# A change to a kernel

A Trainium2 kernel in raw Bass. Each change is traced through the code before it is run; then its result is given, and at the end why.

## The inputs

From the reference program:

~~~python
kernel_name = 'mk_decoder_preln_d1_seqx_r4_e2fa70'
~~~

The reference program's inputs, by name, type and shape:

~~~text
x: float32 [32, 128, 512]
ctx_512: float32 [32, 128, 128]
L0_attn_Wr: float32 [512, 512]
L0_attn_br: float32 [512]
L0_attn_Wk: float32 [512, 512]
L0_attn_bk: float32 [512]
L0_attn_Wv: float32 [512, 512]
L0_attn_bv: float32 [512]
L0_attn_Wg: float32 [512, 512]
L0_attn_bg: float32 [512]
L0_attn_Wo: float32 [512, 512]
L0_attn_bo: float32 [512]
L0_attn_ln_g: float32 [512]
L0_attn_ln_b: float32 [512]
L0_attn_maa_k: float32 [512]
L0_attn_maa_v: float32 [512]
L0_attn_maa_r: float32 [512]
L0_attn_maa_g: float32 [512]
L0_attn_time_decay: float32 [32]
L0_attn_time_faaaa: float32 [32]
L0_ffn_ln_w: float32 [512]
L0_ffn_ln_b: float32 [512]
L0_ffn_W1: float32 [2048, 512]
L0_ffn_b1: float32 [2048]
L0_ffn_W2: float32 [512, 2048]
L0_ffn_b2: float32 [512]
~~~

## The kernel

This version passes the check below. Parts that the changes do not touch are left out, as marked.

~~~python
from contextlib import ExitStack
import numpy as np
import concourse.bass as bass
# ... lines 4 to 10 stand in the diff
ACT = mybir.ActivationFunctionType
AX_X = mybir.AxisListType.X
P = 128
NSEQ = 32
T = 128
C = 512
KT = C // P
H = 32
D = C // H
NKV = 8
GQ = H // NKV
FF = 4 * C
FT = FF // P
# ... lines 24 to 26 left out
PIECES = 16
BLK = 32
EPS = 1e-5
# ... lines 30 to 39 stand in the diff
COLUMNS = ("bv", "bk", "br", "bg", "ln_g", "ln_b", "maa_v", "maa_k", "maa_r", "maa_g")
ROWS = ("bo", "ffn_ln_w", "ffn_ln_b", "b2")
def build(nc, x, ctx_in, weights, w12, columns, rows, heads, b1, masks_in, out):
    with ExitStack() as ctx:
        def sb(name, shape, dtype=F32):
            return ctx.enter_context(nc.sbuf_tensor(name, shape, dtype))
        named = {}
        def sem(name):
            if name not in named:
                named[name] = ctx.enter_context(nc.semaphore(name))
            return named[name]
        rt = ctx.enter_context(nc.psum_tensor("rt", [P, 4 * 512], F32))
        bank_a, bank_b, bank_o, bank_y = (ctx.enter_context(nc.psum_tensor(f"bank_{k}", [P, 512], F32)) for k in "aboy")
        def rtb(g):
            return rt[:, g * 512:(g + 1) * 512]
        wt = {k: sb(f"w_{k}", [P, KT, C]) for k in R_WEIGHTS}
        w1q = sb("w1q", [P, FT, KT, P], BF16)
        w2q = sb("w2q", [P, FT, C], BF16)
# ... lines 58 to 63 left out
        row = {k: sb(f"r_{k}", [P, C]) for k in ROWS}
        bv_row = sb("bv_row", [P, C])
# ... lines 66 to 72 left out
        b1row = sb("b1row", [P, FF])
        xin = [sb(f"xin{i}", [P, C]) for i in range(3)]
# ... lines 75 to 77 left out
        rstd = {k: sb(f"rstd_{k}", [P, 1]) for k in "qxfg"}
# ... lines 79 to 92 left out
        x1 = [sb(f"x1_{i}", [P, C]) for i in range(2)]
# ... lines 94 to 105 left out
        rden = sb("rden", [P, H])
# ... lines 107 to 125 stand in the diff
        atts = [att[:, :, :, :, :],
# ... lines 127 to 136 stand in the diff
            return ap.bitcast(U16).rearrange("p (b two) -> p b two", two=2)[:, :, 1]
        def squares_of(ap):
            return ap.rearrange("p g m k t -> p (g m) k t")
        def by_kind(ap):
            return ap.rearrange("p (k t) -> p k t", k=3).unsqueeze(1).to_broadcast([P, 8, 3, HALF])
        def by_head(ap, i):
            return ap[:, 24 * i:24 * i + 24].rearrange("p (q k) -> p q k", k=3).unsqueeze(3).to_broadcast([P, 8, 3, HALF])
        def per_col(ap):
            return ap.unsqueeze(2).to_broadcast([P, KT, T])
        block = ctx.enter_context(nc.Block())
        @block.sync
        def _(e):
            once = {"masks": (masks[:, :], masks_in), "columns": (all_columns[:, :, :], columns),
                    "heads": (per_head[:, :], heads), "Wv": (wv_rows, weights["Wv"]), "b1": (b1row[:, :], b1)}
            for k in R_WEIGHTS[1:]:
                once[k] = (wt[k][:, :, :], weights[k])
            def load(name):
                dst, src = once[name]
                e.dma_start(dst, src).then_inc(sem(f"sp_{name}"), 16)
            def load_row(k):
# ... lines 157 to 164 stand in the diff
                load_x(n)
# ... lines 166 to 190 left out
            def sums_gathered(n, i, src):
                if n:
                    e.wait_ge(sem("pe_dT"), n)
                e.dma_start(oden[D * i:D * i + D, :], src[D:P:32, :, :].rearrange("g j t -> g (j t)")).then_inc(sem(f"sp_oden{i}"), 16)
# ... lines 195 to 208 left out
            def w12_turned(n):
                e.wait_ge(sem("dve_w_q"), n + 1)
                k, half = n // 2 % 4, n % 2
                if n < 8:
                    dst = w1q[:, 4 * k + 2 * half:4 * k + 2 * half + 2, :, :].rearrange("p m k n -> p (m k) n")
                else:
                    dst = w2q[:, 8 * half:8 * half + 8, k * P:(k + 1) * P]
                e.dma_start(dst, wq[n % 2], transpose=True).then_inc(sem(f"sp_wT{n % 2}"), 16)
            def hidden_turned(n):
# ... lines 218 to 221 left out
                e.dma_start(hqT[:, :, :], h_bf, transpose=True).then_inc(sem("sp_hqT"), 16)
            def gelu_turned(n, i):
# ... lines 224 to 230 stand in the diff
                e.dma_start(out[n], x2[n % 3][:, :]).then_inc(sem(f"sp_out{n % 3}"), 16)
# ... lines 232 to 252 left out
            load_row("ffn_ln_b")
# ... lines 254 to 258 left out
            load("b1")
# ... lines 260 to 262 left out
            load_row("b2")
# ... lines 264 to 633 left out
        def _(e):
# ... lines 635 to 639 left out
            def centre_values():
# ... lines 641 to 643 left out
                for f in range(KT):
                    for c in range(KT):
                        at = f * C + c * P
                        e.matmul(rtb(c)[:, f * P:(f + 1) * P], wv_rows[:, at:at + P], centre[:, :], start=True, stop=True)
                    done = e.matmul(bank_y[:, f * P:(f + 1) * P], col["bv"][:, f:f + 1].to_broadcast([P, P]), centre[:, :],
# ... lines 649 to 658 left out
            def project(name, n, bank, mixed_by):
# ... lines 660 to 662 left out
                for m in range(KT):
                    for c in range(KT):
                        done = e.matmul(bank[:, m * T:(m + 1) * T], wt[f"W{name}"][:, c, m * P:(m + 1) * P],
# ... lines 666 to 683 left out
            def values_r(n, i):
# ... lines 685 to 689 left out
                for mm in range(2):
                    m = 2 * i + mm
                    for g in range(4):
                        done = e.matmul(bank_y[32 * g:32 * g + 32, m * T:m * T + HALF], vp[:, 4 * m + g, :],
                                        atts[i][:, g, mm, 0, :], start=True, stop=True)
                    for a in range(2):
                        for g in range(4):
                            at = a * H * D + 2 * D * (4 * m + g)
                            done = e.matmul(bank_y[32 * g:32 * g + 32, m * T + HALF:(m + 1) * T], vz[:, at:at + 2 * D],
# ... lines 699 to 752 left out
            def up(n, j, bank):
                e.wait_ge(sem("sp_hqT"), 16 * (n + 1))
                if n == 0:
                    for k in (2 * j, 2 * j + 1):
                        e.wait_ge(sem(f"sp_wT{k % 2}"), turned(k))
# ... lines 758 to 761 left out
            def down(n, i):
                e.wait_ge(sem(f"sp_gqT{i}"), 16 * (n + 1))
                if n == 0:
                    e.wait_ge(sem(f"sp_wT{i}"), turned(14 + i))
# ... lines 766 to 1803 left out
        def _(e):
            def norm_stats(name, src):
                e.bn_stats(stats[name][:, :], src).then_inc(sem(f"dve_mv_{name}"), 1)
            def norm_mv(name, n):
# ... lines 1808 to 1812 left out
                if name != "g":
                    e.wait_ge(sem(f"dve_mv_{name}"), 3 * n + 2)
                    e.tensor_scalar(shift[name][:, 0:1], mv[name][:, 0:1], -1.0, None,
                                    ALU.mult).then_inc(sem(f"dve_mv_{name}"), 1)
# ... lines 1817 to 1822 left out
            def stats_f(n):
                e.wait_ge(sem("pool_x2"), n + 1)
                norm_stats("f", x2[n % 3][:, :])
            def stats_g(n):
                e.wait_ge(sem("act_a"), n + 1)
                norm_stats("g", a_bf[n % 2][:, :])
            def differences(n):
                e.wait_ge(sem("act_xT"), n + 1)
                e.tensor_tensor(xx[:, :, :], xT[:, :, 0:T], xT[:, :, 1:T + 1], ALU.subtract).then_inc(sem("dve_xx"), 1)
            def mixed(n, name):
# ... lines 1833 to 1835 left out
                for c in range(KT):
                    done = e.scalar_tensor_tensor(mix[name][:, c, :], xx[:, c, :], col[f"maa_{name}"][:, c:c + 1],
                                                  xT[:, c, 1:T + 1], ALU.mult, ALU.add)
                done.then_inc(sem(f"dve_mix{name}"), 1)
            def spread_v(n):
# ... lines 1841 to 1847 left out
                e.tensor_tensor(
                    vz[:, :].rearrange("p (b n) -> p b n", b=2)[:, :, 0:H * D].rearrange("p b (a c) -> p a b c", c=2 * D)[:, :, :, 0:D],
                    bank_a[:, :].rearrange("p (a b d) -> p a b d", b=2, d=D),
                    bv_row[:, :].rearrange("p (a b d) -> p a b d", b=2, d=D), ALU.add).then_inc(sem("dve_vz"), 1)
            def decayed(n, i):
# ... lines 1853 to 1857 left out
                e.tensor_tensor(atts[i].rearrange("p g m k t -> p g (m k t)"),
                                rt[:, :].rearrange("p (g n) -> p g n", g=4)[:, :, 0:6 * HALF],
                                wm[:, i, :, :, :, :].rearrange("p g m k t -> p g (m k t)"), ALU.mult).then_inc(sem(f"dve_Ra{i}"), 1)
            def gate(n):
                e.wait_ge(sem("act_gt"), n + 1)
                e.wait_ge(sem("act_gh"), n + 1)
                e.scalar_tensor_tensor(gt[:, :, :], gt[:, :, :], 1.0, gh[:, :, :], ALU.add,
                                       ALU.mult).then_inc(sem("dve_gate"), 1)
            def scaled_y(n):
                e.wait_ge(sem("pool_rsG"), n + 1)
                e.tensor_tensor(yT[:, :, :], heads4(bank_y[:, :]), gt[:, :, :], ALU.mult).then_inc(sem("dve_yz"), 1)
            def gated_y(n):
                e.wait_ge(sem("dve_yz"), n + 1)
                e.tensor_tensor(yT[:, :, :], yT[:, :, :], gh[:, :, :], ALU.add).then_inc(sem("dve_yT"), 1)
            def first_sum(n):
# ... lines 1873 to 1876 left out
                e.tensor_tensor(x1[n % 2][:, :], bank_y[:, :], xin[n % 3][:, :], ALU.add).then_inc(sem("dve_x1"), 1)
            def maxima(n, i):
# ... lines 1879 to 1881 left out
                e.tensor_reduce(negm[:, 0:H].rearrange("p (g a j) -> p g j a", g=4, a=2)[:, :, 2 * i:2 * i + 2, :],
                                rt[:, :].rearrange("p (g j a s) -> p g j a s", g=4, j=2, a=2), AX_X, ALU.max,
# ... lines 1884 to 1890 left out
            def normalise_o(n):
# ... lines 1892 to 1895 left out
                e.tensor_tensor(x2[n % 3][:, :].rearrange("p (h j d) -> p h j d", h=NKV, d=D),
                                bank_o[:, :].rearrange("p (j h d) -> p h j d", j=GQ, d=D),
                                rden[:, :].rearrange("p (h j) -> p h j", j=GQ).unsqueeze(3).to_broadcast([P, NKV, GQ, D]),
                                ALU.mult).then_inc(sem("dve_nm"), 1)
            def weighted(n):
                e.wait_ge(sem("dve_mv_g"), 2 * n + 2)
                if n == 0:
                    e.wait_ge(sem("sp_rows"), 16 * 4)
                    e.wait_ge(sem("sp_wT1"), turned(15))
                e.scalar_tensor_tensor(hw[:, :], a_bf[n % 2][:, :], mv["g"][:, 0:1], row["ffn_ln_w"][:, :],
                                       ALU.subtract, ALU.mult).then_inc(sem("dve_hchain"), 1)
            def hidden(n):
                e.wait_ge(sem("dve_hchain"), 6 * n + 1)
                e.wait_ge(sem("act_rs_g"), 2 * n + 2)
                if n:
# ... lines 1911 to 1944 stand in the diff
                if j >= 2:
                    e.wait_ge(sem(f"act_ge{j - 2}"), n + 1)
                elif n:
# ... lines 1948 to 1996 stand in the diff
                e.tensor_tensor(squares_of(wm[:, i, :, :, :, :]), by_kind(minus_dist), by_head(rate, i), ALU.mult).then_inc(sem(f"dve_distance{i}"), 1)
            def bonus_added(i):
                e.wait_ge(sem(f"act_wm{i}"), 1)
                e.wait_ge(sem("pool_diagonal"), i + 1)
                half = wm[:, i, :, :, :, :].rearrange("p g m k t -> p (g m k t)")
                e.tensor_tensor(half, half, att[:, :, :, :, :].rearrange("p g m k t -> p (g m k t)"), ALU.add).then_inc(sem("dve_wm"), 1)
            def halves():
                e.wait_ge(sem("sp_columns"), 16)
                e.wait_ge(sem("sp_masks"), 16)
                e.tensor_scalar(half_bg[:, :], col["bg"], 0.5, None, ALU.mult)
                e.tensor_scalar(half_ln[:, 0, :], col["ln_g"], 0.5, None, ALU.mult)
                e.tensor_scalar(half_ln[:, 1, :], col["ln_b"], 0.5, None, ALU.mult).then_inc(sem("dve_columns"), 1)
# ... lines 2009 to 2108 left out
            hidden(0)
# ... lines 2110 to 2115 stand in the diff
            norm_mv("q", 4)
# ... lines 2117 to 2144 left out
            hidden_pow2(1)
# ... lines 2146 to 2151 stand in the diff
            gelu_pow2(0, 1)
# ... lines 2153 to 2190 left out
            hidden_max(2)
# ... lines 2192 to 2197 stand in the diff
            stats_x(4)
# ... lines 2199 to 2232 left out
            hidden_pow2(3)
# ... lines 2234 to 2239 stand in the diff
            gelu_round(2, 1)
# ... lines 2241 to 2274 left out
            hidden_pow2(4)
# ... lines 2276 to 2281 stand in the diff
            norm_mv("q", 8)
# ... lines 2283 to 2315 left out
            hidden(5)
# ... lines 2317 to 2322 stand in the diff
            spread_v(8)
# ... lines 2324 to 2358 left out
            hidden(6)
# ... lines 2360 to 2365 stand in the diff
            gelu_round(5, 1)
# ... lines 2367 to 2399 left out
            hidden(7)
# ... lines 2401 to 2406 stand in the diff
            gelu_quantised(6, 0)
# ... lines 2408 to 2443 left out
            hidden(8)
# ... lines 2445 to 2450 stand in the diff
            spread_v(11)
# ... lines 2452 to 2486 left out
            hidden_max(9)
# ... lines 2488 to 2493 stand in the diff
            gelu_pow2(8, 1)
# ... lines 2495 to 2529 left out
            hidden(10)
# ... lines 2531 to 2536 stand in the diff
            scaled_y(12)
# ... lines 2538 to 2572 left out
            hidden_max(11)
# ... lines 2574 to 2579 stand in the diff
            scaled_y(13)
# ... lines 2581 to 2615 left out
            hidden(12)
# ... lines 2617 to 2622 stand in the diff
            spread_v(15)
# ... lines 2624 to 2658 left out
            mixed(16, "v")
# ... lines 2660 to 2665 stand in the diff
            scaled_y(15)
# ... lines 2667 to 2701 left out
            hidden(14)
# ... lines 2703 to 2708 stand in the diff
            spread_v(17)
# ... lines 2710 to 2744 left out
            hidden(15)
# ... lines 2746 to 2751 stand in the diff
            gated_y(17)
# ... lines 2753 to 2788 left out
# ... lines 2789 to 2794 stand in the diff
# ... lines 2795 to 2831 left out
# ... lines 2832 to 2837 stand in the diff
# ... lines 2838 to 2874 left out
# ... lines 2875 to 2880 stand in the diff
# ... lines 2881 to 2917 left out
# ... lines 2918 to 2923 stand in the diff
# ... lines 2924 to 2960 left out
# ... lines 2961 to 2966 stand in the diff
# ... lines 2967 to 3004 left out
# ... lines 3005 to 3010 stand in the diff
# ... lines 3011 to 3046 left out
# ... lines 3047 to 3052 stand in the diff
# ... lines 3053 to 3086 left out
            hidden(23)
# ... lines 3088 to 3093 stand in the diff
            gelu_quantised(22, 0)
# ... lines 3095 to 3133 left out
            hidden(24)
# ... lines 3135 to 3140 stand in the diff
            first_sum(26)
# ... lines 3142 to 3181 left out
            hidden_max(25)
# ... lines 3183 to 3188 stand in the diff
            gelu_quantised(24, 1)
# ... lines 3190 to 3221 left out
            hidden_pow2(26)
# ... lines 3223 to 3228 stand in the diff
            gelu_round(25, 1)
# ... lines 3230 to 3264 left out
            gelu_max(26, 1)
# ... lines 3266 to 3271 stand in the diff
            norm_mv("q", 31)
# ... lines 3273 to 3308 left out
            hidden_pow2(28)
# ... lines 3310 to 3315 stand in the diff
            stats_x(30)
# ... lines 3317 to 3345 left out
            scaled_y(31)
# ... lines 3347 to 3352 stand in the diff
            norm_mv("x", 31)
# ... lines 3354 to 3378 left out
            hidden(30)
# ... lines 3380 to 3385 stand in the diff
            up_out(30, 0, bank_a)
# ... lines 3387 to 3398 left out
            hidden(31)
# ... lines 3400 to 3405 stand in the diff
            gelu_quantised(30, 0)
# ... lines 3407 to 3426 left out
        def _(e):
# ... lines 3428 to 3434 left out
            def rstd_exp(name, n):
                per = 2 if name == "g" else 3
                e.wait_ge(sem(f"act_rs_{name}"), per * n + 1)
                e.activation(rstd[name][:, :], logv[name][:, :], ACT.Exp, scale=-0.5).then_inc(sem(f"act_rs_{name}"), 1)
                if name != "g":
                    e.wait_ge(sem(f"dve_mv_{name}"), 3 * n + 3)
                    e.wait_ge(sem(f"act_rs_{name}"), 3 * n + 2)
                    e.activation(shift[name][:, 1:2], shift[name][:, 0:1], ACT.Copy,
                                 scale=rstd[name][:, 0:1]).then_inc(sem(f"act_rs_{name}"), 1)
            def normalise_q(n):
# ... lines 3445 to 3448 left out
                e.activation(xn, xin[n % 3][:, :], ACT.Identity, bias=shift["q"][:, 1:2],
                             scale=rstd["q"][:, 0:1]).then_inc(sem("act_xn"), 1)
            def normalise_x(n):
# ... lines 3452 to 3454 left out
                e.activation(xq[:, :, :].rearrange("p j (h d) -> p j h d", d=D),
                             x1[n % 2][:, :].rearrange("p (h j d) -> p j h d", j=GQ, d=D), ACT.Identity,
                             bias=shift["x"][:, 1:2], scale=rstd["x"][:, 0:1]).then_inc(sem("act_xq"), 1)
            def normalise_f(n):
                e.wait_ge(sem("act_rs_f"), 3 * n + 3)
                if n >= 2:
                    e.wait_ge(sem("dve_res"), n - 1)
                e.activation(a_bf[n % 2][:, :], x2[n % 3][:, :], ACT.Identity, bias=shift["f"][:, 1:2],
                             scale=rstd["f"][:, 0:1]).then_inc(sem("act_a"), 1)
# ... lines 3464 to 3471 left out
            def x_turned(n):
# ... lines 3473 to 3476 left out
                e.activation(xT[:, :, 1:T + 1], heads4(bank_o[:, :]), ACT.Copy).then_inc(sem("act_xT"), 1)
# ... lines 3478 to 3486 left out
            def gate_tanh(n):
# ... lines 3488 to 3490 left out
                for m in range(KT):
                    done = e.activation(gt[:, m, :], bank_b[:, m * T:(m + 1) * T], ACT.Tanh,
                                        bias=half_bg[:, m:m + 1], scale=0.5)
# ... lines 3494 to 3502 left out
            def squares(n):
# ... lines 3504 to 3506 left out
                e.activation(yT[:, :, :], heads4(bank_y[:, :]), ACT.Square).then_inc(sem("act_sq"), 1)
# ... lines 3508 to 3511 left out
            def head_rstd(n):
                e.wait_ge(sem("act_expv"), 2 * n + 1)
                e.activation(yT[:, :, :], yT[:, :, :], ACT.Exp, scale=-0.5).then_inc(sem("act_expv"), 1)
            def queries_x(n):
# ... lines 3516 to 3520 left out
                e.activation(qdense[:, :, :], heads4(rtb(0)), ACT.Copy).then_inc(sem("act_qdense"), 1)
            def maxima_turned(n):
# ... lines 3523 to 3525 left out
                e.activation(negT[:, :], bank_o[0:H, 0:T], ACT.Copy).then_inc(sem("act_neg"), 1)
            def weights_x(n, i):
# ... lines 3528 to 3532 left out
                e.activation(pT[:, :, :].rearrange("p g n -> p (g n)"), rt[:, :], ACT.Exp,
                             scale=float(D) ** -0.5).then_inc(sem(f"act_ex{i}"), 1)
            def out_even(n):
# ... lines 3536 to 3540 left out
                e.activation(odense[:, :, :], heads4(bank_o[:, :]), ACT.Copy).then_inc(sem("act_oT0"), 1)
            def out_odd(n):
# ... lines 3543 to 3546 left out
                e.activation(oT[:, :, :], heads4(bank_o[:, :]), ACT.Copy).then_inc(sem("act_oT1"), 1)
            def values_copied(n):
# ... lines 3549 to 3552 left out
                e.activation(vp[0:HALF, :, :], vz[0:HALF, 0:H * D].rearrange("p (q c) -> p q c", q=PAIRS),
                             ACT.Copy).then_inc(sem("act_vp"), 1)
            def gelu(n, j):
                e.wait_ge(sem(f"dve_ze{j}"), n + 1)
# ... lines 3557 to 3571 stand in the diff
                e.activation(bv_row[:, :], bank_y[:, :], ACT.Copy).then_inc(sem("act_Wv"), 1)
# ... lines 3573 to 4743 left out
        def _(e):
            def mixed(n, name):
# ... lines 4746 to 4748 left out
                for c in range(KT):
                    done = e.tensor_scalar(mix[name][:, c, :], xx[:, c, :], col[f"maa_{name}"][:, c:c + 1], 1.0,
                                           ALU.mult, ALU.mult)
                done.then_inc(sem(f"pool_part{name}"), 1)
                e.wait_ge(sem(f"pool_part{name}"), n + 1)
                e.tensor_tensor(mix[name][:, :, :], mix[name][:, :, :], xT[:, :, 1:T + 1],
                                ALU.add).then_inc(sem(f"pool_mix{name}"), 1)
            def by_parity(n):
# ... lines 4757 to 4762 left out
                e.tensor_scalar(rz[:, :, 0:2, :], rT[:, :, :].rearrange("p k (e t) -> p k e t", e=2), parity[:, 0:1], 1.0,
                                ALU.mult, ALU.mult)
                e.tensor_scalar(rz[:, :, 2, :], rT[:, :, HALF:T], parity[:, 1:2], 1.0, ALU.mult, ALU.mult)
                e.tensor_scalar(rz[:, :, 3, :], rT[:, :, 0:HALF], parity[:, 1:2], 1.0, ALU.mult,
                                ALU.mult).then_inc(sem("pool_rz"), 1)
            def with_bias(n):
# ... lines 4769 to 4772 left out
                e.tensor_tensor(xin[n % 3][:, :], xin[n % 3][:, :], row["bo"][:, :], ALU.add).then_inc(sem("pool_xb"), 1)
            def gate_parts(n):
                e.wait_ge(sem("dve_gate"), n + 1)
                e.tensor_tensor(gh[:, :, :], gt[:, :, :], per_col(half_ln[:, 1, :]), ALU.mult).then_inc(sem("pool_G2"), 1)
                e.wait_ge(sem("pool_G2"), n + 1)
                e.tensor_tensor(gt[:, :, :], gt[:, :, :], per_col(half_ln[:, 0, :]), ALU.mult).then_inc(sem("pool_G1"), 1)
            def gate_rstd(n):
                e.wait_ge(sem("act_expv"), 2 * n + 2)
                e.wait_ge(sem("pool_G1"), n + 1)
                e.tensor_tensor(gt[:, :, :], gt[:, :, :], yT[:, :, :], ALU.mult).then_inc(sem("pool_rsG"), 1)
            def second_sum(n):
# ... lines 4784 to 4800 stand in the diff
                else:
                    e.wait_ge(sem("sp_masks"), 16)
                    e.wait_ge(sem("sp_heads"), 16)
                e.tensor_tensor(squares_of(att[:, :, :, :, :]), by_kind(on_diagonal), by_head(bonus, i), ALU.mult).then_inc(sem("pool_diagonal"), 1)
            def zeros():
                e.memset(vz[:, :], 0.0)
                e.memset(xT[:, :, 0:1], 0.0)
# ... lines 4808 to 4813 stand in the diff
                e.wait_ge(sem("dve_columns"), 1)
# ... lines 4815 to 4850 left out
# ... lines 4851 to 4856 stand in the diff
# ... lines 4857 to 5153 left out
def constants():
    s, t = np.arange(P)[:, None], np.arange(T)[None, :]
    head = np.arange(P) // D
    distance = np.where(s < t, s + 1 - t, -NEVER)
    kinds = [np.concatenate([distance[:HALF, :HALF]] * 2)] + [distance[:, HALF:]] * 2
    diagonals = [np.concatenate([np.eye(HALF)] * 2)] + [np.eye(P)[:, HALF:]] * 2
    return np.concatenate([
        np.eye(P),
        (head[:, None] == head[None, :]) / D,
        np.eye(P) - (head[:, None] == head[None, :]) / D,
        *kinds, *diagonals,
        head[:, None] % 2 == np.arange(2),
    ], 1).astype(np.float32)
def kernel(**inputs):
# ... lines 5168 to 5171 left out
    def give(name, a):
        arrays[name] = np.ascontiguousarray(a)
        return nc.dram_tensor(name, arrays[name].shape, mybir.dt.from_np(arrays[name].dtype),
                              kind="ExternalInput").ap()
    get = lambda k: np.asarray(inputs[k])
    x = give("x", get("x"))
    heads_of = np.zeros((NSEQ, T, NKV, 2 * D), np.float32)
    heads_of[..., :D] = get("ctx_512").reshape(NSEQ, T, NKV, D)
    heads_of[..., D] = 1.0
    turned = heads_of.reshape(NSEQ, T, 4, 2, 2 * D).transpose(0, 2, 4, 3, 1)
    alone = np.zeros((NSEQ, 4, 2, D, 2, T), np.float32)
    for a in range(2):
        alone[:, :, a, :, a, :] = turned[:, :, :D, a, :]
# ... lines 5185 to 5192 stand in the diff
    rows = {k: give(f"row_{k}", get(v).reshape(1, C)).to_broadcast([P, C]) for k, v in names.items()}
    pairs = np.arange(H).reshape(2, 2, 4, 2).transpose(0, 2, 1, 3).reshape(PAIRS, 2)
# ... lines 5195 to 5201 stand in the diff
    result = run_bass_kernel_spmd(nc, [arrays], core_ids=[0])
    return result.results[0]["out"]
~~~

## The check

Each version is built for the chip and then run in the instruction-level simulator with its race detector on. The run must end, and the outputs must be finite and agree with the reference within bounds. A version can fail by a data race, a semaphore race, a deadlock, NaN or inf, wrong values, a read of memory that it has not written, or a refusal by the build. The simulator fills memory that was never written with NaN and refuses most reads of bytes that still belong to an earlier tile.

## Change 1, to the kernel above

~~~diff
--- before.py
+++ after.py
@@ -4,7 +4,7 @@
 from concourse import mybir
 F32 = mybir.dt.float32
 BF16 = mybir.dt.bfloat16
-FP16 = mybir.dt.float16
+I16 = mybir.dt.int16
 U16 = mybir.dt.uint16
 I8 = mybir.dt.int8
 ALU = mybir.AluOpType
@@ -30,10 +30,9 @@
 EPS_HEAD = 64e-5
 LEAST_RATE, MOST_RATE, NEVER = 1e-12, 1e4, 1e16
 EXP_BITS = 0x7F80
-LEAST_HALF = 0x0080
-TO_INT = 5 * 0x0080
-TOP = 127.0 / 32.0
-MAGIC16 = 48.0
+LEAST = 2.0 ** -126
+STEPS, MOST = 32.0, 127.0
+UNSCALE = 2.0 ** -20
 TABLE_EXP = "natural_log_exp_and_others"
 TABLE_GELU = "gelu_apprx_tanh_and_others"
 R_WEIGHTS = ("Wv", "Wk", "Wr", "Wg", "Wo")
@@ -107,19 +106,21 @@
         x2 = [sb(f"x2_{i}", [P, C]) for i in range(3)]
         a_bf = [sb(f"a{i}", [P, C], BF16) for i in range(2)]
         hw = sb("hw", [P, C])
-        hz = sb("hz", [P, 2 * C], BF16)
-        h_bf = hz[:, 0:C]
-        h_int = hw[:, 0:C // 4].bitcast(I8)
-        z_bf = [hz[:, C:2 * C], sb("z_bf", [P, C], BF16)[:, :]]
-        o_bf = sb("o_bf", [P, C], BF16)
+        hz = sb("hz", [P, 2 * C + C // BLK], BF16)
+        h_bf, h_all, z_even = hz[:, 0:C], hz[:, 0:C + C // BLK], hz[:, C + C // BLK:]
+        zo = sb("zo", [P, 2 * C], BF16)
+        z_bf, o_bf = [z_even, zo[:, 0:C]], zo[:, C:2 * C]
         hqT = sb("hqT", [P, KT, T], BF16)
-        gmem = sb("gmem", [P, FF])
-        g_bf = gmem[:, 0:FF // 2].bitcast(BF16)
-        gqT = gmem[:, FF // 2:FF].bitcast(BF16).rearrange("p (t n) -> p t n", t=FT)
-        wst = [gmem[:, i * (FF // 2):(i + 1) * (FF // 2)] for i in range(2)]
-        w_int = [w[:, 0:FF // 8].bitcast(I8) for w in wst]
-        wq = [hz[:, :], hw[:, :].bitcast(BF16)]
-        sizes = (("h", 16), ("g0", 32), ("g1", 32), ("w0", 32), ("w1", 32))
+        FH, FA = FF // 2, FF // 2 + FF // 2 // BLK
+        gmem = sb("gmem", [P, 2 * FA])
+        g_all = [gmem[:, i * FA // 2:(i + 1) * FA // 2].bitcast(BF16) for i in range(2)]
+        g_bf = [g[:, 0:FH] for g in g_all]
+        gqT = gmem[:, FA:FA + FH].bitcast(BF16).rearrange("p (t n) -> p t n", t=FT)
+        w_all = [gmem[:, i * FA:(i + 1) * FA] for i in range(2)]
+        wst = [w[:, 0:FH] for w in w_all]
+        w_int = [t[:, :].bitcast(I16) for t in (x2[2], zo)]
+        wq = [hz[:, 0:2 * C], hw[:, :].bitcast(BF16)]
+        sizes = (("h", 16), ("g0", 32), ("g1", 32))
         amax = {k: sb(f"amax_{k}", [P, n]) for k, n in sizes}
         unit, pow2 = ({k: sb(f"{name}_{k}", [P, n], BF16) for k, n in sizes} for name in ("unit", "pow2"))
         wv_rows = pT[:, :, :].rearrange("p g n -> p (g n)")
@@ -127,10 +128,20 @@
                 wv_rows[:, 0:24 * HALF].rearrange("p (g m k t) -> p g m k t", g=4, m=2, k=3)]
         def turned(n):
             return 16 * (n // 2 + 1)
-        def blocks(ap):
-            return ap.rearrange("p (b k) -> p b k", k=BLK)
+        def steps(ap, nb):
+            return ap.rearrange("p (k b) -> p k b", b=nb)
+        def blocks(ap, nb):
+            return ap.rearrange("p (k b) -> p b k", b=nb)
         def per_block(ap, nb):
-            return ap[:, 0:nb].unsqueeze(2).to_broadcast([P, nb, BLK])
+            return ap[:, 0:nb].unsqueeze(1).to_broadcast([P, BLK, nb])
+        def pieces_out(n):
+            if n < 8:
+                return wq[n % 2].rearrange("p (m k b) -> p k m b", m=2, b=C // BLK)
+            return steps(wq[n % 2], 32)
+        def pieces_in(n, ap):
+            if n < 8:
+                return ap.rearrange("p k (m b) -> p k m b", m=2)
+            return ap
         def heads4(ap):
             return ap.rearrange("p (h t) -> p h t", h=4)
         def upper(ap):
@@ -157,8 +168,8 @@
                 e.dma_start(row[k][:, :], rows[k]).then_inc(sem("sp_rows"), 16)
             def load_w12(n):
                 if n >= 2:
-                    e.wait_ge(sem("dve_w_q"), n - 1)
-                e.dma_start(wst[n % 2], w12[n // 2, :, n % 2 * (FF // 2):(n % 2 + 1) * (FF // 2)]).then_inc(sem(f"sp_w{n % 2}"), 16)
+                    e.wait_ge(sem("act_w_int"), n - 1)
+                e.dma_start(wst[n % 2], w12[n // 2, :, n % 2 * FH:(n % 2 + 1) * FH]).then_inc(sem(f"sp_w{n % 2}"), 16)
             def next_x(n):
                 if n >= 3:
                     e.wait_ge(sem("dve_x1"), n - 2)
@@ -224,7 +235,7 @@
                 e.wait_ge(sem(f"dve_gq{i}"), n + 1)
                 if n:
                     e.wait_ge(sem(f"pe_down{i}"), n)
-                e.dma_start(gqT[:, 8 * i:8 * i + 8, :], g_bf[:, 2 * C * i:2 * C * (i + 1)],
+                e.dma_start(gqT[:, 8 * i:8 * i + 8, :], g_bf[i],
                             transpose=True).then_inc(sem(f"sp_gqT{i}"), 16)
             def store(n):
                 e.wait_ge(sem("pool_y"), n + 1)
@@ -1911,34 +1922,38 @@
                     e.wait_ge(sem("sp_hqT"), 16 * n)
                 else:
                     e.wait_ge(sem("sp_wT0"), turned(14))
-                e.scalar_tensor_tensor(h_bf, hw[:, :], rstd["g"][:, 0:1], row["ffn_ln_b"][:, :],
-                                       ALU.mult, ALU.add).then_inc(sem("dve_hchain"), 1)
-            def block_max(key, src, after, n, name):
+                by_block = "p (b k) -> p b k"
+                e.scalar_tensor_tensor(blocks(h_bf, 16), hw[:, :].rearrange(by_block, b=16), rstd["g"][:, 0:1],
+                                       row["ffn_ln_b"][:, :].rearrange(by_block, b=16), ALU.mult,
+                                       ALU.add).then_inc(sem("dve_hchain"), 1)
+            def block_max(key, src, nb, after, n, name):
                 e.wait_ge(sem(after), n)
-                e.tensor_reduce(amax[key][:, :], blocks(src), AX_X, ALU.max,
+                e.tensor_reduce(amax[key][:, 0:nb], blocks(src, nb), AX_X, ALU.max,
                                 apply_absolute_value=True).then_inc(sem(name), 1)
-            def block_floor(key, name, n, steps):
-                e.wait_ge(sem(name), n)
-                e.tensor_scalar(upper(amax[key][:, :]), upper(amax[key][:, :]), LEAST_HALF + steps, steps,
-                                ALU.max, ALU.subtract).then_inc(sem(name), 1)
             def block_pow2(key, name, n):
                 e.wait_ge(sem(name), n)
                 bits = upper(amax[key][:, :])
                 e.tensor_scalar(pow2[key][:, :].bitcast(U16), bits, EXP_BITS, None, ALU.bitwise_and)
                 return e.tensor_scalar(unit[key][:, :].bitcast(U16), bits, EXP_BITS, EXP_BITS,
                                        ALU.bitwise_and, ALU.bitwise_xor)
+            def to_steps(half):
+                return e.tensor_scalar(half.bitcast(I16), half, STEPS, MOST, ALU.mult, ALU.min)
             def hidden_max(n):
-                block_max("h", h_bf, "dve_hchain", 6 * n + 2, "dve_hchain")
+                if n == 0:
+                    e.wait_ge(sem("pool_floors"), 1)
+                block_max("h", h_all, 16, "dve_hchain", 6 * n + 2, "dve_hchain")
             def hidden_pow2(n):
-                block_floor("h", "dve_hchain", 6 * n + 3, TO_INT)
-                block_pow2("h", "dve_hchain", 6 * n + 4).then_inc(sem("dve_hchain"), 1)
+                block_pow2("h", "dve_hchain", 6 * n + 3).then_inc(sem("dve_hchain"), 1)
             def hidden_scale(n):
+                e.wait_ge(sem("dve_hchain"), 6 * n + 4)
+                e.tensor_tensor(steps(h_bf, 16), steps(h_bf, 16), per_block(unit["h"], 16),
+                                ALU.mult).then_inc(sem("dve_hchain"), 1)
+            def hidden_round(n):
                 e.wait_ge(sem("dve_hchain"), 6 * n + 5)
-                e.tensor_tensor(blocks(h_int), blocks(h_bf), per_block(unit["h"], 16),
-                                ALU.mult).then_inc(sem("dve_hchain"), 1)
+                to_steps(h_bf).then_inc(sem("dve_hchain"), 1)
             def hidden_quantised(n):
                 e.wait_ge(sem("dve_hchain"), 6 * n + 6)
-                e.tensor_tensor(blocks(h_bf), blocks(h_int), per_block(pow2["h"], 16),
+                e.tensor_tensor(steps(h_bf, 16), steps(h_bf.bitcast(I16), 16), per_block(pow2["h"], 16),
                                 ALU.mult).then_inc(sem("dve_hq"), 1)
             def up_out(n, j, bank):
                 e.wait_ge(sem(f"pe_z{j}"), n + 1)
@@ -1948,49 +1963,46 @@
                     e.wait_ge(sem(f"act_ge{j + 2}"), n)
                 else:
                     e.wait_ge(sem("sp_b1"), 16)
-                e.scalar_tensor_tensor(z_bf[j % 2], bank[:, :], 0.25, b1row[:, j * C:(j + 1) * C], ALU.mult,
+                e.scalar_tensor_tensor(z_bf[j % 2], bank[:, :], UNSCALE, b1row[:, j * C:(j + 1) * C], ALU.mult,
                                        ALU.add).then_inc(sem(f"dve_ze{j}"), 1)
             def gelu_max(n, i):
                 e.wait_ge(sem(f"act_ge{2 * i}"), n + 1)
-                block_max(f"g{i}", g_bf[:, 2 * C * i:2 * C * (i + 1)], f"act_ge{2 * i + 1}", n + 1, f"dve_gchain{i}")
+                if n == 0:
+                    e.wait_ge(sem("pool_floors"), 1)
+                block_max(f"g{i}", g_all[i], 32, f"act_ge{2 * i + 1}", n + 1, f"dve_gchain{i}")
             def gelu_pow2(n, i):
-                block_floor(f"g{i}", f"dve_gchain{i}", 4 * n + 1, 0)
-                block_pow2(f"g{i}", f"dve_gchain{i}", 4 * n + 2).then_inc(sem(f"dve_gchain{i}"), 1)
+                block_pow2(f"g{i}", f"dve_gchain{i}", 3 * n + 1).then_inc(sem(f"dve_gchain{i}"), 1)
             def gelu_round(n, i):
-                half = g_bf[:, 2 * C * i:2 * C * (i + 1)]
                 e.wait_ge(sem(f"pool_gsc{i}"), n + 1)
-                e.tensor_scalar(half.bitcast(FP16), half, TOP, MAGIC16, ALU.min, ALU.add).then_inc(sem(f"dve_gchain{i}"), 1)
+                to_steps(g_bf[i]).then_inc(sem(f"dve_gchain{i}"), 1)
             def gelu_quantised(n, i):
-                half = g_bf[:, 2 * C * i:2 * C * (i + 1)]
-                e.wait_ge(sem(f"dve_gchain{i}"), 4 * n + 4)
-                e.scalar_tensor_tensor(blocks(half), blocks(half.bitcast(FP16)), MAGIC16, per_block(pow2[f"g{i}"], 32),
-                                       ALU.subtract, ALU.mult).then_inc(sem(f"dve_gq{i}"), 1)
+                e.wait_ge(sem(f"dve_gchain{i}"), 3 * n + 3)
+                e.tensor_tensor(steps(g_bf[i], 32), steps(g_bf[i].bitcast(I16), 32), per_block(pow2[f"g{i}"], 32),
+                                ALU.mult).then_inc(sem(f"dve_gq{i}"), 1)
             def second_out(n):
                 e.wait_ge(sem("pe_down1"), n + 1)
                 if n:
                     e.wait_ge(sem("dve_res"), n)
                     e.wait_ge(sem("pool_y"), n)
-                e.scalar_tensor_tensor(o_bf[:, :], bank_y[:, :], 0.25, row["b2"][:, :], ALU.mult,
+                e.scalar_tensor_tensor(o_bf, bank_y[:, :], UNSCALE, row["b2"][:, :], ALU.mult,
                                        ALU.add).then_inc(sem("dve_o"), 1)
             def residual(n):
                 e.wait_ge(sem("dve_o"), n + 1)
                 if n:
                     e.wait_ge(sem("pool_y"), n)
-                e.tensor_tensor(o_bf[:, :], a_bf[n % 2][:, :], o_bf[:, :], ALU.add).then_inc(sem("dve_res"), 1)
+                e.tensor_tensor(o_bf, a_bf[n % 2][:, :], o_bf, ALU.add).then_inc(sem("dve_res"), 1)
             def w12_scale(n):
-                key = f"w{n % 2}"
+                key = f"g{n % 2}"
                 e.wait_ge(sem(f"sp_w{n % 2}"), 16 * (n // 2 + 1))
-                e.tensor_reduce(amax[key][:, :], blocks(wst[n % 2]), AX_X, ALU.max,
+                e.tensor_reduce(amax[key][:, :], blocks(w_all[n % 2], 32), AX_X, ALU.max,
                                 apply_absolute_value=True).then_inc(sem("dve_wchain"), 1)
-                block_floor(key, "dve_wchain", 2 * n + 1, TO_INT)
-                block_pow2(key, "dve_wchain", 2 * n + 2).then_inc(sem("dve_w_pow2"), 1)
+                block_pow2(key, "dve_wchain", n + 1).then_inc(sem("dve_w_pow2"), 1)
             def w12_quantise(n):
-                key = f"w{n % 2}"
                 e.wait_ge(sem("act_w_int"), n + 1)
                 if n >= 2:
                     e.wait_ge(sem(f"sp_wT{n % 2}"), turned(n - 2))
-                e.tensor_tensor(blocks(wq[n % 2]), blocks(w_int[n % 2]), per_block(pow2[key], 32),
-                                ALU.mult).then_inc(sem("dve_w_q"), 1)
+                e.tensor_tensor(pieces_out(n), pieces_in(n, steps(w_int[n % 2], 32)),
+                                pieces_in(n, per_block(pow2[f"g{n % 2}"], 32)), ALU.mult).then_inc(sem("dve_w_q"), 1)
             def distances(i):
                 e.wait_ge(sem("dve_rate"), 1)
                 e.wait_ge(sem("sp_masks"), 16)
@@ -2110,6 +2122,7 @@
             hidden_max(0)
             hidden_pow2(0)
             hidden_scale(0)
+            hidden_round(0)
             hidden_quantised(0)
             spread_v(3)
             first_sum(2)
@@ -2146,6 +2159,7 @@
             gelu_round(0, 0)
             scaled_y(3)
             hidden_scale(1)
+            hidden_round(1)
             gelu_quantised(0, 0)
             hidden_quantised(1)
             gated_y(3)
@@ -2192,6 +2206,7 @@
             hidden_pow2(2)
             gelu_max(1, 1)
             hidden_scale(2)
+            hidden_round(2)
             hidden_quantised(2)
             gelu_pow2(1, 1)
             first_sum(4)
@@ -2234,6 +2249,7 @@
             scaled_y(5)
             gated_y(5)
             hidden_scale(3)
+            hidden_round(3)
             norm_mv("q", 7)
             gelu_quantised(2, 0)
             hidden_quantised(3)
@@ -2276,6 +2292,7 @@
             gelu_round(3, 0)
             gelu_quantised(3, 0)
             hidden_scale(4)
+            hidden_round(4)
             hidden_quantised(4)
             spread_v(7)
             scaled_y(6)
@@ -2317,6 +2334,7 @@
             hidden_max(5)
             hidden_pow2(5)
             hidden_scale(5)
+            hidden_round(5)
             hidden_quantised(5)
             gelu_pow2(4, 1)
             scaled_y(7)
@@ -2360,6 +2378,7 @@
             hidden_max(6)
             hidden_pow2(6)
             hidden_scale(6)
+            hidden_round(6)
             hidden_quantised(6)
             gelu_pow2(5, 1)
             spread_v(9)
@@ -2401,6 +2420,7 @@
             hidden_max(7)
             hidden_pow2(7)
             hidden_scale(7)
+            hidden_round(7)
             hidden_quantised(7)
             gelu_pow2(6, 1)
             gelu_round(6, 0)
@@ -2445,6 +2465,7 @@
             hidden_max(8)
             hidden_pow2(8)
             hidden_scale(8)
+            hidden_round(8)
             gelu_max(7, 1)
             hidden_quantised(8)
             scaled_y(10)
@@ -2488,6 +2509,7 @@
             mixed(12, "v")
             hidden_pow2(9)
             hidden_scale(9)
+            hidden_round(9)
             hidden_quantised(9)
             gelu_max(8, 1)
             stats_q(13)
@@ -2531,6 +2553,7 @@
             hidden_max(10)
             hidden_pow2(10)
             hidden_scale(10)
+            hidden_round(10)
             hidden_quantised(10)
             gelu_max(9, 1)
             spread_v(13)
@@ -2574,6 +2597,7 @@
             mixed(14, "v")
             hidden_pow2(11)
             hidden_scale(11)
+            hidden_round(11)
             hidden_quantised(11)
             gelu_max(10, 1)
             spread_v(14)
@@ -2617,6 +2641,7 @@
             hidden_max(12)
             hidden_pow2(12)
             hidden_scale(12)
+            hidden_round(12)
             hidden_quantised(12)
             gelu_max(11, 1)
             scaled_y(14)
@@ -2660,6 +2685,7 @@
             hidden_max(13)
             hidden_pow2(13)
             hidden_scale(13)
+            hidden_round(13)
             hidden_quantised(13)
             gelu_max(12, 1)
             stats_q(17)
@@ -2703,6 +2729,7 @@
             hidden_max(14)
             hidden_pow2(14)
             hidden_scale(14)
+            hidden_round(14)
             hidden_quantised(14)
             gelu_max(13, 1)
             stats_q(18)
@@ -2746,6 +2773,7 @@
             hidden_max(15)
             hidden_pow2(15)
             hidden_scale(15)
+            hidden_round(15)
             hidden_quantised(15)
             gelu_max(14, 1)
             scaled_y(17)
@@ -2789,6 +2817,7 @@
             hidden_max(16)
             hidden_pow2(16)
             hidden_scale(16)
+            hidden_round(16)
             hidden_quantised(16)
             gelu_max(15, 1)
             spread_v(19)
@@ -2832,6 +2861,7 @@
             hidden_max(17)
             hidden_pow2(17)
             hidden_scale(17)
+            hidden_round(17)
             hidden_quantised(17)
             gelu_max(16, 1)
             spread_v(20)
@@ -2875,6 +2905,7 @@
             hidden_max(18)
             hidden_pow2(18)
             hidden_scale(18)
+            hidden_round(18)
             hidden_quantised(18)
             gelu_max(17, 1)
             scaled_y(20)
@@ -2918,6 +2949,7 @@
             hidden_max(19)
             hidden_pow2(19)
             hidden_scale(19)
+            hidden_round(19)
             hidden_quantised(19)
             gelu_max(18, 1)
             scaled_y(21)
@@ -2961,6 +2993,7 @@
             hidden_max(20)
             hidden_pow2(20)
             hidden_scale(20)
+            hidden_round(20)
             hidden_quantised(20)
             gelu_max(19, 1)
             stats_q(24)
@@ -3005,6 +3038,7 @@
             hidden_max(21)
             hidden_pow2(21)
             hidden_scale(21)
+            hidden_round(21)
             hidden_quantised(21)
             gelu_max(20, 1)
             scaled_y(23)
@@ -3047,6 +3081,7 @@
             hidden_max(22)
             hidden_pow2(22)
             hidden_scale(22)
+            hidden_round(22)
             hidden_quantised(22)
             gelu_max(21, 1)
             spread_v(25)
@@ -3088,6 +3123,7 @@
             hidden_max(23)
             hidden_pow2(23)
             hidden_scale(23)
+            hidden_round(23)
             hidden_quantised(23)
             gelu_max(22, 1)
             gelu_round(22, 0)
@@ -3135,6 +3171,7 @@
             hidden_max(24)
             hidden_pow2(24)
             hidden_scale(24)
+            hidden_round(24)
             hidden_quantised(24)
             gelu_round(23, 0)
             gelu_quantised(23, 0)
@@ -3183,6 +3220,7 @@
             first_sum(27)
             hidden_pow2(25)
             hidden_scale(25)
+            hidden_round(25)
             stats_x(27)
             hidden_quantised(25)
             gelu_round(24, 1)
@@ -3223,6 +3261,7 @@
             scaled_y(28)
             gelu_pow2(25, 1)
             hidden_scale(26)
+            hidden_round(26)
             gated_y(28)
             hidden_quantised(26)
             spread_v(29)
@@ -3266,6 +3305,7 @@
             hidden_max(27)
             hidden_pow2(27)
             hidden_scale(27)
+            hidden_round(27)
             hidden_quantised(27)
             gelu_pow2(26, 1)
             first_sum(29)
@@ -3310,6 +3350,7 @@
             gated_y(30)
             gelu_round(27, 1)
             hidden_scale(28)
+            hidden_round(28)
             hidden_quantised(28)
             gelu_quantised(27, 1)
             first_sum(30)
@@ -3347,6 +3388,7 @@
             gated_y(31)
             hidden_pow2(29)
             hidden_scale(29)
+            hidden_round(29)
             hidden_quantised(29)
             first_sum(31)
             stats_x(31)
@@ -3380,6 +3422,7 @@
             hidden_max(30)
             hidden_pow2(30)
             hidden_scale(30)
+            hidden_round(30)
             hidden_quantised(30)
             second_out(29)
             residual(29)
@@ -3400,6 +3443,7 @@
             hidden_max(31)
             hidden_pow2(31)
             hidden_scale(31)
+            hidden_round(31)
             hidden_quantised(31)
             gelu_max(30, 1)
             gelu_round(30, 0)
@@ -3557,15 +3601,19 @@
                 if n:
                     e.wait_ge(sem(f"sp_gqT{j // 2}"), 16 * n)
                 else:
-                    e.wait_ge(sem("dve_w_q"), PIECES)
-                e.activation(g_bf[:, j * C:(j + 1) * C], z_bf[j % 2], ACT.Gelu_apprx_tanh).then_inc(sem(f"act_ge{j}"), 1)
+                    e.wait_ge(sem("pool_floors"), 1)
+                e.activation(g_bf[j // 2][:, j % 2 * C:(j % 2 + 1) * C], z_bf[j % 2],
+                             ACT.Gelu_apprx_tanh).then_inc(sem(f"act_ge{j}"), 1)
             def decays(i):
                 half = wm[:, i, :, :, :, :].rearrange("p g m k t -> p (g m k t)")
                 e.wait_ge(sem(f"dve_distance{i}"), 1)
                 e.activation(half, half, ACT.Exp).then_inc(sem(f"act_wm{i}"), 1)
             def w12_rounded(n):
                 e.wait_ge(sem("pool_w_scale"), n + 1)
-                e.activation(w_int[n % 2], wst[n % 2], ACT.Copy).then_inc(sem("act_w_int"), 1)
+                if n >= 2:
+                    e.wait_ge(sem("dve_w_q"), n - 1)
+                e.activation(w_int[n % 2].bitcast(I8)[:, 1::2], wst[n % 2], ACT.Copy,
+                             scale=STEPS).then_inc(sem("act_w_int"), 1)
             def centred():
                 e.wait_ge(sem("pe_centred"), 1)
                 e.activation(wt["Wv"][:, :, :].rearrange("p k n -> p (k n)"), rt[:, :], ACT.Copy).then_inc(sem("act_Wv"), 1)
@@ -4784,17 +4832,22 @@
                 e.wait_ge(sem("dve_nm"), n + 1)
                 e.tensor_tensor(x2[n % 3][:, :], x2[n % 3][:, :], x1[n % 2][:, :], ALU.add).then_inc(sem("pool_x2"), 1)
             def gelu_scale(n, i):
-                half = g_bf[:, 2 * C * i:2 * C * (i + 1)]
-                e.wait_ge(sem(f"dve_gchain{i}"), 4 * n + 3)
-                e.tensor_tensor(blocks(half), blocks(half), per_block(unit[f"g{i}"], 32),
+                e.wait_ge(sem(f"dve_gchain{i}"), 3 * n + 2)
+                e.tensor_tensor(steps(g_bf[i], 32), steps(g_bf[i], 32), per_block(unit[f"g{i}"], 32),
                                 ALU.mult).then_inc(sem(f"pool_gsc{i}"), 1)
             def last_sum(n):
                 e.wait_ge(sem("dve_res"), n + 1)
-                e.tensor_tensor(x2[n % 3][:, :], x2[n % 3][:, :], o_bf[:, :], ALU.add).then_inc(sem("pool_y"), 1)
+                e.tensor_tensor(x2[n % 3][:, :], x2[n % 3][:, :], o_bf, ALU.add).then_inc(sem("pool_y"), 1)
             def w12_scaled(n):
-                w = blocks(wst[n % 2])
+                w = steps(wst[n % 2], 32)
                 e.wait_ge(sem("dve_w_pow2"), n + 1)
-                e.tensor_tensor(w, w, per_block(unit[f"w{n % 2}"], 32), ALU.mult).then_inc(sem("pool_w_scale"), 1)
+                e.tensor_tensor(w, w, per_block(unit[f"g{n % 2}"], 32), ALU.mult).then_inc(sem("pool_w_scale"), 1)
+            def floors():
+                e.wait_ge(sem("dve_w_q"), PIECES)
+                e.memset(h_all[:, C:], LEAST)
+                for g in g_all:
+                    done = e.memset(g[:, FH:], LEAST)
+                done.then_inc(sem("pool_floors"), 1)
             def bonuses(i):
                 if i:
                     e.wait_ge(sem("dve_wm"), 1)
@@ -4808,6 +4861,10 @@
                 e.memset(qx[:, :, :, :], 0.0)
                 e.memset(negm[:, H:], 0.0)
                 e.memset(oden[:, :], 0.0)
+                for w in w_all:
+                    e.memset(w[:, FH:], LEAST)
+                for w in w_int:
+                    e.memset(w.bitcast(F32), 0.0)
                 e.memset(eps[:, :], EPS)
                 e.memset(eps_head[:, :], EPS_HEAD).then_inc(sem("pool_zeros"), 1)
                 e.wait_ge(sem("sp_columns"), 16)
@@ -4851,6 +4908,7 @@
             second_sum(0)
             by_parity(3)
             w12_scaled(15)
+            floors()
             mixed(3, "g")
             gate_rstd(2)
             with_bias(3)
@@ -5185,8 +5243,9 @@
     ctx_in = give("ctx", np.stack([v.reshape(NSEQ, P, 2 * P) for v in (heads_of, turned, alone)], 2))
     weights = {k: give(k, get(f"L0_attn_{k}").T.reshape(KT, P, C).transpose(1, 0, 2)) for k in R_WEIGHTS[1:]}
     weights["Wv"] = give("Wv", get("L0_attn_Wv").reshape(KT, P, C).transpose(1, 0, 2))
-    w1 = get("L0_ffn_W1").reshape(4, 4, P, C).transpose(0, 2, 1, 3).reshape(4, P, FF)
-    w12 = give("w12", np.concatenate([w1, get("L0_ffn_W2").reshape(4, P, FF)]))
+    steps_out = np.arange(FF).reshape(2, FF // 2 // BLK, BLK).transpose(0, 2, 1).reshape(FF)
+    w1 = get("L0_ffn_W1")[steps_out].reshape(4, 2, 2, P, C // BLK, BLK).transpose(0, 3, 1, 5, 2, 4).reshape(4, P, FF)
+    w12 = give("w12", np.concatenate([w1, get("L0_ffn_W2")[:, steps_out].reshape(4, P, FF)]))
     columns = give("columns", np.stack([get(f"L0_attn_{k}").reshape(KT, P).T for k in COLUMNS], 1))
     names = {"bo": "L0_attn_bo", "ffn_ln_w": "L0_ffn_ln_w", "ffn_ln_b": "L0_ffn_ln_b",
              "b2": "L0_ffn_b2"}
@@ -5195,7 +5254,7 @@
     order = np.stack([np.concatenate([pairs[:, a:a + 1], pairs], 1).reshape(3 * PAIRS) for a in range(2)])
     heads = np.concatenate([get("L0_attn_time_decay")[order], get("L0_attn_time_faaaa")[order]], 1)
     heads = give("heads", np.repeat(heads, HALF, 0))
-    b1 = give("b1", get("L0_ffn_b1").reshape(1, FF)).to_broadcast([P, FF])
+    b1 = give("b1", get("L0_ffn_b1")[steps_out].reshape(1, FF)).to_broadcast([P, FF])
     masks_in = give("const_masks", constants())
     out = nc.dram_tensor("out", (NSEQ, T, C), F32, kind="ExternalOutput").ap()
     build(nc, x, ctx_in, weights, w12, columns, rows, heads, b1, masks_in, out)
~~~

### Trace

1. The diff, in order.
- Constants: `I16`, `LEAST`, `STEPS`, `MOST`, `UNSCALE` replace the fp16 magic and the floor constants.
- Buffers: `hz` is now 1040 bf16 and holds `h_all`, `z_even` and `wq[0]`. `zo` holds `z_bf[1]` and `o_bf`. `gmem` is 2112 fp32. `w_int` moves to `x2[2]` and `zo`. The "w0"/"w1" statistics are merged into "g0"/"g1".
- Views: blocks go from `(b k)` to `(k b)`; `pieces_out` and `pieces_in` are new.
- Sync: `load_w12` waits on `act_w_int`; `gelu_turned` reads `g_bf[i]`.
- Vector: `block_floor` is gone, `hidden_round` is added in every iteration, and the gelu chain goes from 4 to 3 counts.
- Scalar: `gelu` waits on `pool_floors`; `w12_rounded` writes the odd bytes of `w_int`.
- Pool: new `floors()`, called once after `w12_scaled(15)`, and new memsets in `zeros()`.
- Host: W1, W2 and b1 are permuted by `steps_out`.

2. Sizes. FH = 1024 and FA = 1024 + 32 = 1056. `g_all[i]` is 528 fp32, or 1056 bf16. `gqT` is `gmem[:, 1056:2080]`, or 2048 bf16 = 16 × 128. `h_all` is 528 = 33 × 16, and `z_even` is columns 528 to 1039, which is 512 wide. `x2[2]` gives 512 × 2 = 1024 I16, and `zo` gives 1024. All shapes fit. `gmem` grows by 256 bytes per partition and `hz` by 32, while `w0`/`w1` statistics go.

3. Scale arithmetic. With exponent field E, `unit` has field 255−E, so it is 2^(1−e) where the maximum is about 2^e. Then x·unit lies below 4, and times 32 gives at most 127 after `MOST`. The step is q = x·2^(6−e), so q·pow2 = 64x. The weights put q in the high byte of an I16, which is 256q, giving 2^14·x. The product is 2^20, and `UNSCALE` is 2^-20. This closes for both matmuls.

4. Is the permutation consistent? W1 reshaped to `(4, 2, 2, P, 16, 32)` and transposed gives per piece (k, m, b), 32 × 2 × 16. `pieces_out` stores it as m, then (k b), which is the column order of `h_bf`. The FF order of `steps_out` is (half, k, b) with 32 blocks, the order `blocks(g_all[i], 32)` reads, and b1 and W2 take the same order. It closes.

5. Hidden chain counts per n: weighted 1, hidden 2, max 3, pow2 4, scale 5, round 6. The waits are 6n+2, +3, +4, +5 and +6, and the total stays 6 for `hidden(n)` at 6n+1. The gelu chain is max 1, pow2 2, round 3; Pool waits 3n+2 and quantise 3n+3. For n=31 the last is 96 of 96. These agree.

6. Reuse in the weight loop. `load_w12(n)` waits `act_w_int` ≥ n−1, so piece n−2 was read by Scalar, and the scaling on Pool came before that. `w12_rounded(n)` waits `dve_w_q` ≥ n−1, so `w_int[n % 2]` has been read by the quantise of n−2. The statistics `g0`/`g1` are rewritten by `w12_scale(n)`, whose load implies Pool has read `unit`; `pow2` is read on Vector. In the earlier version the load itself waited for quantise n−2, so that quantise had to precede scale n in Vector's program, and no call in that prologue is shown altered. That leaves piece 15 with `dve_w_q` ≥ 14, as needed.

7. The floors in `w_all` are written in `zeros()`; `w12_scale(0)` waits only for `sp_w0`. Whether an earlier Vector wait orders it behind `pool_zeros` stands in left-out lines (2009 to 2108). No verdict rests on this.

8. What does `floors()` overwrite, and are all its earlier readers done? It waits `dve_w_q` ≥ 16, the end of `w12_quantise(15)`. The floors in `g_all` are gmem fp32 columns 512 to 527 and 1040 to 1055, inside `w_all[0]`. Their last readers are Vector's reduce, Pool's scaling and Scalar's rounding of piece 14, all before `dve_w_q` = 15. That part is ordered.

9. The other memset is `e.memset(h_all[:, C:], LEAST)`: `hz` columns 512 to 527. `wq[0]` is `hz[:, 0:2 * C]`, columns 0 to 1023, so these columns also hold quantised weights of even pieces. Piece 14 is the last even one. Its reader is `e.dma_start(dst, wq[n % 2], transpose=True).then_inc(sem(f"sp_wT{n % 2}"), 16)`, issued after `dve_w_q` ≥ 15 and complete only when `sp_wT0` reaches `turned(14)` = 16 × 8 = 128.

10. Does `dve_w_q` = 16 imply `sp_wT0` = 128? `w12_quantise(15)` waits `act_w_int` ≥ 16 and `sp_wT1` ≥ `turned(13)` = 112. Neither concerns transpose 14. `act_w_int` 16 needs `pool_w_scale` 16 and `dve_w_q` 14, and the load of piece 15 needs `act_w_int` 14. Transpose 14 appears nowhere in that chain.

11. Could another Vector wait supply it? `hidden(0)` waits `sp_wT0` at `turned(14)`, precisely to protect `h_bf`. But `hidden(0)` needs `dve_hchain` ≥ 1 from `weighted(0)`, which waits `sp_wT1` at `turned(15)`, and that transpose needs `dve_w_q` ≥ 16. So `hidden(0)` comes after the count on which Pool is released. `down(0, 0)` on the tensor engine waits `turned(14)`, later still, since gelu itself waits for `pool_floors`.

12. Could the DMA queue order close it? Piece 13's `sp_wT1` completing says nothing of piece 14. The Trainium skill, on DMA, says only a transfer's full semaphore count shows it finished. Pool's own `w12_scaled(15)` waits only `dve_w_pow2` 16. Pool may therefore write columns 512 to 527 while the transpose still reads them.

13. The earlier code had no such access: Pool did not write `hz`, and the removed gelu wait on `dve_w_q` protected only `gmem`. The consequence on data would be 2^-126 in some W2 weights.

14. Remaining place: `x2[2]` and `zo` are next written by `normalise_o(2)` and `up_out(0, 1, …)` on Vector, after the quantises that read them. `hidden_max(0)` waits `pool_floors`, so the floor is written before its reduce.

15. Weighing: arithmetic, counts and shapes hold. The memset of `h_all[:, C:]` against transpose 14's read of `wq[0]` has no ordering on the printed lines, whatever the timing. Wrong values would be only its possible consequence. The forecast is a data race on `hz` columns 512 to 527.

Verdict before the run: it fails with a data race (chance of passing: 8 in 100).

### Result

The version failed with a data race.

~~~text
RaceCondition: Single-core race (core 0)
WRITE(hz) without proper synchronization with prior op READ(hz) that updates sp_wT0 to 128, but this WRITE only waited on sp_wT0 >= 112. The prior op is SDMA packets on HWDGE queue of SP (qSPDynamicHW) engines 0,1,2,3,4,5,6,7,8,9,10,11,12,13,14,15 (#66 on engine 0).
Prior Instruction I-174 :  SP DmaTransposeAnt wait:S[dve_w_q]>=15 out=[dt.bfloat16@w2q_set+384:[[8192, 128], [512, 8], [1, 128]]] in=[dt.bfloat16@hz_set:[[1040, 128], [1, 1024]]] tile_src_rows=16 tile_src_cols=128  update:S[sp_wT0]+=16
Current Instruction I-19341 :  PL Memset wait:S[dve_w_q]>=16 out=[dt.bfloat16@hz_set+512:[[1040, 128], [1, 16]]] mode=Const constant=128 
~~~

## Trying a fix

Steps 9 to 12 found it. The Memset I-19341 writes 16 bf16 columns from 512 of `hz`; I-174 reads 1024 from 0. The 128 is the count that piece 14's transpose completes. Pool's waits imply only 112. `floors()` needs `sp_wT0` at `turned(14)`.

~~~diff
--- before.py
+++ after.py
@@ -4845,4 +4845,5 @@
             def floors():
                 e.wait_ge(sem("dve_w_q"), PIECES)
+                e.wait_ge(sem("sp_wT0"), turned(14))
                 e.memset(h_all[:, C:], LEAST)
                 for g in g_all:
~~~

The full count 128 on `sp_wT0` means that the transpose of piece 14, the last reader of `wq[0]`, has finished before `h_all[:, C:]` is written. Even pieces raise that semaphore eight times, so 128 is its last value. The transpose waits only for `dve_w_q` 15, which Pool has already supplied, so no cycle appears. No buffer or count changes. The remaining risk is a later fault, such as wrong values from the int16 steps, hidden by this early stop. Chance of passing: 88 in 100.

The patched version passed the check.

The run confirms that waiting for 128 on `sp_wT0` cures the race and that it hid no later fault that the check can see; the patched version was not run on a chip. The forecast's "which Pool has already supplied" is false: Vector raises `dve_w_q` in `w12_quantise`. What is given up is overlap of transpose 14 with Pool, including the `g_all` floors, which do not need this wait; those memsets could stand before it.

## Why change 1 failed

The deciding rule is that a DMA's own semaphore shows its reads finished only at its full count, and that the count of its producer, unless the waits behind that count cover that DMA, shows nothing of them; the first half comes from the Trainium skill's page on DMA.

Before the change, no printed Pool line wrote `hz`, and Vector's `hidden(0)` held its own write behind `turned(14)`.

The result on a chip could be wrong: nothing there orders the memset after the reads, so 2^-126 could land in W2 weights. Not run.

The trace in hindsight. The forecast was right, by the right cause. Steps 8 to 12 decided it, and they hold. The message's 112 is on `sp_wT0`, through `w12_quantise(14)` waiting for `turned(12)`, which step 10 did not name; the 112 in step 10 is on `sp_wT1`.

Step 7 left open whether `w12_scale(0)` is ordered behind `pool_zeros`, since lines are left out; the patched version leaves that code alone and passes, which settles it for the checker only. Step 6 rested on the left-out order of Vector's prologue calls, and step 13 on Pool lines not all printed. The data consequence in step 13 was not run.

To carry over. When a new write goes into a buffer that also serves as a DMA source, check that the write is ordered after that DMA's reads for the last piece using that slot; a wait for its full completion count gives this. The producer's count, even one piece later, does not show that the transfer has finished reading, unless the waits behind that count cover that transfer.
